# A change to a kernel

A Trainium2 kernel in raw Bass. Each change is traced through the code before it is run; then its result is given, and at the end why.

## The inputs

The reference program's inputs, by name, type and shape:

~~~text
x: float32 [6250, 256]
src: int32 [206250]
dst: int32 [206250]
L0_gnn_W: float32 [3, 256, 256]
L0_gnn_al: float32 [3, 8, 32]
L0_gnn_ar: float32 [3, 8, 32]
L0_gnn_b: float32 [3, 256]
L0_mix_Wqkv: float32 [1536, 256]
L0_mix_Wout: float32 [256, 512]
L0_mix_bout: float32 [256]
L0_ffn_router_w: float32 [8, 256]
L0_ffn_w1: float32 [8, 256, 256]
L0_ffn_b1: float32 [8, 256]
L0_ffn_w2: float32 [8, 256, 256]
L0_ffn_b2: float32 [8, 256]
~~~

## The kernel

This version passes the check below. Parts that the changes do not touch are left out, as marked.

~~~python
import concourse.bass as bass
from concourse import mybir
from contextlib import ExitStack
F32 = mybir.dt.float32
BF16 = mybir.dt.bfloat16
I32 = mybir.dt.int32
U32 = mybir.dt.uint32
ALU = mybir.AluOpType
ACT = mybir.ActivationFunctionType
AX = mybir.AxisListType
P = 128
NODES, FEAT = 6250, 256
EDGES = 2 * 100000 + NODES
HEADS, HD = 8, 32
LAYERS = 3
FC = FEAT // P
# ... lines 17 to 29 stand in the diff
EPS = 1e-5
MH, MD = 8, 64
INNER = MH * MD
PAIRS = INNER // P
EXPERTS = 8
def need(eng, sem, count):
    if not isinstance(count, int) or count > 0:
        eng.wait_ge(sem, count)
def steps(eng, total, unroll, step, tail=0):
# ... lines 39 to 46 left out
def uses(n, slot, slots):
    return (n - slot) // slots
def slot_total(total, slot, slots):
    return (total - 1 - slot) // slots + 1
def heads_of(ap, width):
    return ap.rearrange("p (h k) -> p h k", k=width)
def constants(nc, T):
    with ExitStack() as ctx:
        made = ctx.enter_context(nc.semaphore("const_made"))
        with nc.Block() as block:
            @block.gpsimd
            def _(pool):
                pool.memset(T.ident[:, :], 0.0).then_inc(made, 1)
                pool.wait_ge(made, 1)
                pool.affine_select(out=T.ident[:, :], in_=T.ident[:, :], compare_op=ALU.not_equal, fill=1.0,
                                   base=0, pattern=[[-1, P]], channel_multiplier=1).then_inc(made, 1)
                pool.iota(T.row[:, :], pattern=[[1, P]], base=0, channel_multiplier=0,
# ... lines 64 to 104 stand in the diff
                count = [0]
                def link(ins, name=None):
                    count[0] += 1
                    ins.then_inc(step, 1)
                    dve.wait_ge(step, count[0])
                    if name:
                        done[name] = count[0]
# ... lines 112 to 126 stand in the diff
                link(dve.memset(edge[:, 1:8], 0.0), "edge")
                dve.wait_ge(gathered, 2 * CH * 16)
                link(dve.tensor_copy(src_f[:, :, :], src_v[:, :, :]), "src_f")
                for c in range(CH):
                    link(dve.tensor_scalar(loc[:, c, :], dst_v[:, c, :], win_base[:, c:c + 1], None, ALU.add))
                link(dve.tensor_scalar(inside[:, :, :], loc[:, :, :], 0.0, None, ALU.is_ge))
# ... lines 133 to 140 stand in the diff
                link(dve.tensor_tensor(prev[:, :, :], key[:, :, :], prev[:, :, :], ALU.not_equal))
# ... lines 142 to 175 stand in the diff
                sp.wait_ge(dtab, 16)
# ... lines 177 to 195 stand in the diff
        k[0] += 1
        ins.then_inc(sem, 1)
        dve.wait_ge(sem, k[0])
    link(dve.tensor_copy(T.er3[:, :, 0, :], T.er[:, :, :]))
    link(dve.tensor_tensor(tmp, T.er[:, :, :], T.er3[:, :, 0, :], ALU.subtract))
# ... lines 201 to 203 left out
def weights(nc, T, W, al, ar, wkv_t):
    with ExitStack() as ctx:
        def sb(name, shape, dt=F32):
            return ctx.enter_context(nc.sbuf_tensor(name, shape, dt))
# ... lines 208 to 211 left out
        loaded = ctx.enter_context(nc.semaphore("w_loaded"))
        step = ctx.enter_context(nc.semaphore("w_step"))
        with nc.Block() as block:
            @block.sync
            def _(sp):
                sp.dma_start(w_in[:, :, :, :], W.rearrange("l (c p) n -> p l c n", p=P)).then_inc(loaded, 16)
                for j, a in enumerate((al, ar)):
                    sp.dma_start(a_in[:, j, :, :], a.rearrange("l h d -> l (h d)")[None, :, :]
                                 .to_broadcast([P, LAYERS, FEAT])).then_inc(loaded, 16)
                sp.dma_start(T.wkv[:, :, :], wkv_t.rearrange("(c p) n -> p c n", p=P)).then_inc(loaded, 16)
            @block.vector
            def _(dve):
                n = [0]
                def link(ins):
                    n[0] += 1
                    ins.then_inc(step, 1)
                    dve.wait_ge(step, n[0])
                dve.wait_ge(loaded, 64)
# ... lines 230 to 242 left out
def first_nodes(nc, T, x):
    with ExitStack() as ctx:
        def sb(name, shape, dt=F32):
            return ctx.enter_context(nc.sbuf_tensor(name, shape, dt))
        def sem(name):
            return ctx.enter_context(nc.semaphore(name))
        def ps(name, shape):
            return ctx.enter_context(nc.psum_tensor(name, shape, F32))
        S = 2
# ... lines 252 to 257 left out
        rows = sb("rows", [P, S, ROW])
# ... lines 259 to 267 left out
        row_ps = ps("row_ps", [P, EXT])
# ... lines 269 to 280 left out
                def step(n, u):
                    need(sp, xn_done, n - 1)
                    sp.dma_start(xs[:, u, :], x[bass.ds(n * P, P), :]).then_inc(x_in[u], 16)
# ... lines 284 to 286 left out
                def step(n, u):
                    need(pool, xt_done, n + 1)
                    pool.dma_start(T.xt_d[bass.ds(n * P, P), :], xt[:, u, :, :].rearrange("p c n -> p (c n)")
                                   ).then_inc(xt_stored[u], 16)
                    need(pool, row_out, n + 1)
                    pool.dma_start(T.rows_d[0][bass.ds(n * P, P), :], rows[:, u, :]).then_inc(row_stored[u], 16)
# ... lines 293 to 417 left out
def mix_matrix(nc, T, wq, wo_t):
    with ExitStack() as ctx:
        def sb(name, shape, dt=F32):
            return ctx.enter_context(nc.sbuf_tensor(name, shape, dt))
# ... lines 422 to 427 left out
        loaded, cleared, diag_done, a_done, a_out, g_done, g_out = [
            ctx.enter_context(nc.semaphore("m_" + s)) for s in
            ("loaded", "cleared", "diag", "a", "a_out", "g", "g_out")]
        with nc.Block() as block:
            @block.sync
            def _(sp):
                sp.dma_start(wq_sb[:, :, :], wq.rearrange("(q p) n -> p q n", p=P)).then_inc(loaded, 16)
                sp.dma_start(wo_sb[:, :, :], wo_t.rearrange("(q p) n -> p q n", p=P)).then_inc(loaded, 16)
            @block.vector
            def _(dve):
# ... lines 438 to 450 left out
            def _(pe):
                pe.wait_ge(loaded, 32)
# ... lines 453 to 457 left out
                for c in range(FC):
                    for q in range(PAIRS):
                        t = nc.tensor.matmul(g_ps[c][:, :], wq_sb[:, q, c * P:(c + 1) * P], a_sb[:, q, :],
                                             start=(q == 0), stop=(q == PAIRS - 1))
# ... lines 462 to 492 stand in the diff
        def _(sp):
            def step(n, u):
                need(sp, S.resc_made, N0 + n - GS + 1)
                sp.dma_start(S.loc_row[:, u, :], T.loc_d[bass.ds(n * BE, BE)][None, :].to_broadcast([P, BE])
                             ).then_inc(S.tables[u], 16)
                sp.dma_start(S.flags[:, u, :], T.flag_d[bass.ds(n * BE, BE + 1)][None, :]
                             .to_broadcast([HEADS, BE + 1])).then_inc(S.tables[u], 16)
            steps(sp, NB, GS, step, tail=1)
# ... lines 501 to 522 stand in the diff
                m, b = S.fwd[:, u % 2, :], S.bwd[:, u % 2, :]
                first = isinstance(n, int) and n == 0
                need(dve, S.e_t_ready, N0 + n + 1)
# ... lines 526 to 623 stand in the diff
                t.then_inc(S.er_ready, 1)
# ... lines 625 to 631 stand in the diff
            def turn_maxima(n, u):
                need(pe, S.below_ready, N0 + n)
# ... lines 634 to 688 stand in the diff
        self.drop = sb("drop", [HEADS, 1])
        self.drop_diag = sb("drop_diag", [HEADS, HEADS])
# ... lines 691 to 701 stand in the diff
        self.summed = sem("summed")
        self.hot_t_ready = sem("hot_t_ready")
        self.er_ready = sem("er_ready")
        self.er_summed = sem("er_summed")
        self.pre_ready = sem("pre_ready")
        self.e_ready = sem("e_ready")
        self.e_t_ready = sem("e_t_ready")
# ... lines 709 to 726 stand in the diff
            return ctx.enter_context(nc.sbuf_tensor(f"u{l}_{name}", shape, dt))
        def sem(name):
            return ctx.enter_context(nc.semaphore(f"u{l}_{name}"))
# ... lines 730 to 732 left out
        z = sb("z", [P, 2, FEAT])
        zt = sb("zt", [P, 2, FC, P])
# ... lines 735 to 741 stand in the diff
        stored = [sem("stored0"), sem("stored1")]
        with nc.Block() as block:
            @block.sync
            def _(sp):
                sp.dma_start(b_sb[:, :], bias[l:l + 1, :].to_broadcast([P, FEAT])).then_inc(loaded, 16)
                def step(n, u):
                    need(sp, row_out, n + 1)
                    sp.dma_start(T.rows_d[l + 1][bass.ds(n * P, P), :], rows[:, u, :]).then_inc(stored[u], 16)
                steps(sp, NT, 2, step)
                for u in range(2):
                    sp.wait_ge(stored[u], 16 * slot_total(NT, u, 2))
            @block.vector
            def _(dve):
                dve.wait_ge(loaded, 16)
                def step(n, u):
# ... lines 757 to 762 left out
                    dve.tensor_tensor(heads_of(y[:, u, :], HD), w[:, :, 0:HD],
                                      den[:, u, :].unsqueeze(2).to_broadcast([P, HEADS, HD]), ALU.mult).then_inc(div, 1)
                    need(dve, div, n + 1)
                    dve.tensor_tensor(y[:, u, :], y[:, u, :], b_sb[:, :], ALU.add).then_inc(biased, 1)
# ... lines 767 to 774 left out
            def _(act):
                def step(n, u):
                    need(act, turned, n + 1)
                    need(act, row_done, n - 1)
                    nc.scalar.activation(zt[:, u, :, :].rearrange("p c n -> p (c n)"), zt_ps[u][:, 0:FEAT],
                                         ACT.Copy).then_inc(zt_done, 1)
                    need(act, row_done, n + 1)
                    need(act, stored[u], 16 * uses(n, u, 2))
                    nc.scalar.activation(rows[:, u, :], row_ps[u][:, 0:ROW], ACT.Copy).then_inc(row_out, 1)
                    nc.scalar.activation(T.er_flat[:, bass.ds(n * HEADS, HEADS)], row_ps[u][:, ROW:EXT],
                                         ACT.Copy).then_inc(er_done, 1)
                steps(act, NT, 2, step)
            @block.tensor
            def _(pe):
                def step(n, u):
                    turn(n, u)
                    if not isinstance(n, int) or n > 0:
                        row(n - 1, 1 - u)
                def turn(n, u):
# ... lines 794 to 798 left out
                    t.then_inc(turned, 1)
                def row(n, u):
# ... lines 801 to 809 left out
            def _(pool):
                pool.wait_ge(div, NT)
                pool.memset(T.acc[:, :], 0.0).then_inc(S.acc_cleared, 1)
def feed_forward(nc, T, bias, x, bout, router_t, w1, b1, w2, b2, out):
    with ExitStack() as ctx:
        def sb(name, shape, dt=F32):
            return ctx.enter_context(nc.sbuf_tensor("f_" + name, shape, dt))
        def sem(name):
            return ctx.enter_context(nc.semaphore("f_" + name))
        def ps(name):
            return ctx.enter_context(nc.psum_tensor("f_" + name + "_ps", [P, 512], F32))
        w1_sb = sb("w1", [P, EXPERTS, FC, FEAT])
        w2_sb = sb("w2", [P, EXPERTS, FC, FEAT])
        b1_sb = sb("b1", [P, EXPERTS, FC])
        b2_sb = sb("b2", [EXPERTS, FEAT])
        rt_sb = sb("rt", [P, FC, EXPERTS])
        bias_sb = sb("bias", [P, FEAT])
# ... lines 827 to 855 left out
        stored = [sem("stored0"), sem("stored1")]
        x_in = [sem("x_in0"), sem("x_in1")]
        K = 23
        with nc.Block() as block:
# ... lines 860 to 870 left out
                def step(n, u):
                    need(sp, front, K * (n - 1))
                    sp.dma_start(xin[:, u, :], x[bass.ds(n * P, P), :]).then_inc(x_in[u], 16)
                    sp.dma_start(xt[:, u, :, :].rearrange("p c n -> p (c n)"), T.xt_d[bass.ds(n * P, P), :]
                                 ).then_inc(x_in[u], 16)
# ... lines 876 to 878 left out
                def step(n, u):
                    need(pool, added, EXPERTS * (n + 1))
                    k = NODES - (NT - 1) * P if isinstance(n, int) and n == NT - 1 else P
                    pool.dma_start(out[bass.ds(n * P, k), :], res[0:k, u, :]).then_inc(stored[u], 16)
# ... lines 883 to 889 left out
                    def link(ins, carry=False):
                        k[0] += 1
                        ins.then_inc(front, 1)
                        dve.wait_ge(front, K * n + k[0])
                        if carry:
                            dve.sem_inc(passed, 1)
# ... lines 896 to 949 left out
                def step(n, u):
                    begin(n, u)
                    for e in range(4):
                        expert(n, u, e)
                    if not isinstance(n, int) or n + 1 < NT:
                        before(n + 1, 1 - u)
                    for e in range(4, EXPERTS):
                        expert(n, u, e)
                steps(dve, NT, 2, step, tail=1)
            @block.scalar
            def _(act):
# ... lines 961 to 971 left out
                def expert(n, u, e):
                    k = EXPERTS * n + e
                    for j in range(FC):
# ... lines 975 to 977 left out
                        nc.scalar.activation(hid[:, e % 2, j, :], h_ps[j][:, 0:P], ACT.Gelu,
                                             bias=b1_sb[:, e, j:j + 1]).then_inc(gelu, 1)
                act.wait_ge(loaded, 80)
                before(0, 0)
                def step(n, u):
                    for e in range(4):
                        expert(n, u, e)
                    if not isinstance(n, int) or n + 1 < NT:
                        before(n + 1, 1 - u)
                    for e in range(4, EXPERTS):
                        expert(n, u, e)
                steps(act, NT, 2, step, tail=1)
            @block.tensor
            def _(pe):
                def before(n, u):
# ... lines 993 to 1003 left out
                    t.then_inc(turned, 1)
# ... lines 1005 to 1010 left out
                    nc.tensor.transpose(turn_ps[0:EXPERTS, FEAT:FEAT + P], comb[:, u, :],
                                        T.ident[:, :]).then_inc(comb_turned, 1)
# ... lines 1013 to 1032 left out
                pe.wait_ge(loaded, 80)
                before(0, 0)
                pe.wait_ge(w_in, 32)
                def step(n, u):
# ... lines 1037 to 1041 left out
                    if not isinstance(n, int) or n + 1 < NT:
                        before(n + 1, 1 - u)
                    for e in range(4, EXPERTS):
                        expand(n, u, e)
                        if e > 4:
                            contract(n, u, e - 1)
                    contract(n, u, EXPERTS - 1)
# ... lines 1049 to 1062 stand in the diff
            return ctx.enter_context(nc.sbuf_tensor(name, shape, dt))
# ... lines 1064 to 1080 stand in the diff
            weights(nc, T, W, al, ar, wkv_t)
            first_nodes(nc, T, x)
            mix_matrix(nc, T, wq, wo_t)
        T.acc = sb("acc", [P, NT * ROW])
# ... lines 1085 to 1091 left out
def kernel(x, src, dst, L0_gnn_W, L0_gnn_al, L0_gnn_ar, L0_gnn_b, L0_mix_Wqkv, L0_mix_Wout, L0_mix_bout,
           L0_ffn_router_w, L0_ffn_w1, L0_ffn_b1, L0_ffn_w2, L0_ffn_b2):
    import numpy as np
    import concourse.bacc as bacc
    from concourse.bass_utils import run_bass_kernel_spmd
    def laid(a):
        return np.ascontiguousarray(a)
# ... lines 1099 to 1112 stand in the diff
        "w1": laid(L0_ffn_w1), "b1": laid(L0_ffn_b1), "w2": laid(L0_ffn_w2), "b2": laid(L0_ffn_b2),
    }
    nc = bacc.Bacc("TRN2", target_bir_lowering=False, num_devices=1)
    arrays = {f"in_{k}": a for k, a in ins.items()}
    args = {k: nc.dram_tensor(f"in_{k}", a.shape, mybir.dt.from_np(a.dtype), kind="ExternalInput").ap()
            for k, a in ins.items()}
    out = nc.dram_tensor("out", (NODES, FEAT), F32, kind="ExternalOutput").ap()
    program(nc, out=out, **args)
    r = run_bass_kernel_spmd(nc, [arrays], core_ids=[0])
    return r.results[0]["out"]
~~~

## The check

Each version is built for the chip and then run in the instruction-level simulator with its race detector on. The run must end, and the outputs must be finite and agree with the reference within bounds. A version can fail by a data race, a semaphore race, a deadlock, NaN or inf, wrong values, a read of memory that it has not written, or a refusal by the build. The simulator fills memory that was never written with NaN and refuses most reads of bytes that still belong to an earlier tile.

## Change 1, to the kernel above

~~~diff
--- before.py
+++ after.py
@@ -17,13 +17,13 @@
 NT = -(-NODES // P)
 NODES_PAD = NT * P
 ET = -(-EDGES // P)
-BV = 8
-VISITS = -(-(ET + NT - 1) // BV) * BV
-NB = VISITS // BV
-TILES = VISITS - NT + 1
-CH = -(-VISITS // P)
+BT = 6
+BE = BT * P
+SLOTS = 4
+NB = -(-(-(-ET // BT) + NT - 1) // SLOTS) * SLOTS
+GROUPS = NB - NT + 1
+CH = -(-NB // P)
 VP = CH * P
-BE = BV * P
 ROW = HEADS * (HD + 1)
 EXT = ROW + HEADS
 NEG = -1.0e30
@@ -64,41 +64,42 @@
                           allow_small_or_imprecise_dtypes=True).then_inc(made, 1)
                 pool.iota(T.col[:, :], pattern=[[0, 1]], base=0, channel_multiplier=1,
                           allow_small_or_imprecise_dtypes=True).then_inc(made, 1)
-                pool.wait_ge(made, 4)
-def edge_tables(nc, T, dst_last, src_tiles, dst_tiles):
+                pool.memset(T.one[:, :], 1.0).then_inc(made, 1)
+                pool.wait_ge(made, 5)
+def edge_tables(nc, T, dst_last, src_groups, dst_groups):
     with ExitStack() as ctx:
         def sb(name, shape, dt=F32):
             return ctx.enter_context(nc.sbuf_tensor(name, shape, dt))
         def sem(name):
             return ctx.enter_context(nc.semaphore(name))
-        last = sb("last", [P, TILES], I32)
-        tile_no = sb("tile_no", [P, TILES], I32)
-        path = sb("path", [P, TILES])
-        below = sb("below", [P, TILES])
+        last = sb("last", [P, GROUPS], I32)
+        group_no = sb("group_no", [P, GROUPS], I32)
+        path = sb("path", [P, GROUPS])
+        below = sb("below", [P, GROUPS])
         visit_i = sb("visit_i", [P, CH], I32)
         visit = sb("visit", [P, CH])
-        tile_of = sb("tile_of", [P, CH])
-        tile_idx = sb("tile_idx", [P, CH], I32)
+        group_of = sb("group_of", [P, CH])
+        group_idx = sb("group_idx", [P, CH], I32)
         win_of = sb("win_of", [P, CH])
         win_i = sb("win_i", [P, CH], I32)
         win_base = sb("win_base", [P, CH])
-        src_v = sb("src_v", [P, CH, P], I32)
-        dst_v = sb("dst_v", [P, CH, P], I32)
-        src_f = sb("src_f", [P, CH, P])
-        loc = sb("loc", [P, CH, P])
-        inside = sb("inside", [P, CH, P])
-        locm = sb("locm", [P, CH, P])
-        locb = sb("locb", [P, CH, P], BF16)
-        key = sb("key", [P, CH, P])
-        prev = sb("prev", [P, CH, P])
+        src_v = sb("src_v", [P, CH, BE], I32)
+        dst_v = sb("dst_v", [P, CH, BE], I32)
+        src_f = sb("src_f", [P, CH, BE])
+        loc = sb("loc", [P, CH, BE])
+        inside = sb("inside", [P, CH, BE])
+        locm = sb("locm", [P, CH, BE])
+        locb = sb("locb", [P, CH, BE], BF16)
+        key = sb("key", [P, CH, BE])
+        prev = sb("prev", [P, CH, BE])
         edge = sb("edge", [1, 8])
         banks = [ctx.enter_context(nc.psum_tensor(f"tp{i}", [P, 512], F32)) for i in range(8)]
         loaded, iotas, step, gathered, turned, evacuated, stored, shifted, dtab = map(sem, (
             "tab_loaded", "tab_iotas", "tab_step", "tab_gathered", "tab_turned", "tab_evacuated",
             "tab_stored", "tab_shifted", "tab_dtab"))
-        groups = [(4 * g, min(4, CH - 4 * g)) for g in range(-(-CH // 4))]
-        NG = len(groups)
         done = {}
+        blocks = [(j, c) for j in range(BT) for c in range(CH)]
+        lots = [(w, blocks[i:i + 4]) for w in range(2) for i in range(0, len(blocks), 4)]
         with nc.Block() as block:
             @block.vector
             def _(dve):
@@ -112,15 +113,15 @@
                 dve.wait_ge(loaded, 16)
                 link(dve.tensor_scalar(last[:, :], last[:, :], 7, None, ALU.arith_shift_right))
                 dve.wait_ge(iotas, 2)
-                link(dve.tensor_tensor(path[:, :], last[:, :], tile_no[:, :], ALU.add))
+                link(dve.tensor_tensor(path[:, :], last[:, :], group_no[:, :], ALU.add))
                 link(dve.tensor_copy(visit[:, :], visit_i[:, :]))
                 for c in range(CH):
                     link(dve.tensor_scalar(below[:, :], path[:, :], visit[:, c:c + 1], None, ALU.is_lt, ALU.add,
-                                           accum_out=tile_of[:, c:c + 1]))
-                link(dve.tensor_tensor(win_of[:, :], visit[:, :], tile_of[:, :], ALU.subtract))
-                link(dve.tensor_scalar(tile_of[:, :], tile_of[:, :], float(TILES - 1), None, ALU.min))
+                                           accum_out=group_of[:, c:c + 1]))
+                link(dve.tensor_tensor(win_of[:, :], visit[:, :], group_of[:, :], ALU.subtract))
+                link(dve.tensor_scalar(group_of[:, :], group_of[:, :], float(GROUPS - 1), None, ALU.min))
                 link(dve.tensor_scalar(win_of[:, :], win_of[:, :], float(NT - 1), None, ALU.min))
-                link(dve.tensor_copy(tile_idx[:, :], tile_of[:, :]), "tile_idx")
+                link(dve.tensor_copy(group_idx[:, :], group_of[:, :]), "group_idx")
                 link(dve.tensor_copy(win_i[:, :], win_of[:, :]), "win")
                 link(dve.tensor_scalar(win_base[:, :], win_of[:, :], -float(P), None, ALU.mult))
                 link(dve.memset(edge[:, 0:1], -2.0))
@@ -133,8 +134,8 @@
                 link(dve.scalar_tensor_tensor(inside[:, :, :], loc[:, :, :], float(P - 1), inside[:, :, :],
                                               ALU.is_le, ALU.mult))
                 link(dve.scalar_tensor_tensor(locm[:, :, :], loc[:, :, :], 1.0, inside[:, :, :], ALU.add, ALU.mult))
-                link(dve.tensor_scalar(locm[:, :, :], locm[:, :, :], -1.0, None, ALU.add))
-                link(dve.tensor_copy(locb[:, :, :], locm[:, :, :]), "locm")
+                link(dve.tensor_scalar(locm[:, :, :], locm[:, :, :], -1.0, None, ALU.add), "locm")
+                link(dve.tensor_copy(locb[:, :, :], locm[:, :, :]), "locb")
                 link(dve.scalar_tensor_tensor(key[:, :, :], dst_v[:, :, :], 1.0, inside[:, :, :], ALU.add, ALU.mult))
                 link(dve.tensor_scalar(key[:, :, :], key[:, :, :], -1.0, None, ALU.add), "key")
                 dve.wait_ge(shifted, 16)
@@ -142,34 +143,37 @@
                 link(dve.tensor_scalar(prev[:, :, :], prev[:, :, :], NEG, None, ALU.mult), "flag")
             @block.gpsimd
             def _(pool):
-                pool.iota(tile_no[:, :], pattern=[[1, TILES]], base=0, channel_multiplier=0).then_inc(iotas, 1)
+                pool.iota(group_no[:, :], pattern=[[1, GROUPS]], base=0, channel_multiplier=0).then_inc(iotas, 1)
                 pool.iota(visit_i[:, :], pattern=[[P, CH]], base=0, channel_multiplier=1).then_inc(iotas, 1)
-                pool.wait_ge(step, done["tile_idx"])
+                pool.wait_ge(step, done["group_idx"])
                 for c in range(CH):
-                    for table, rows in ((src_v, src_tiles), (dst_v, dst_tiles)):
+                    for table, rows in ((src_v, src_groups), (dst_v, dst_groups)):
                         pool.indirect_dma_start(
                             table[:, c, :], None, rows,
-                            bass.IndirectOffsetOnAxis(ap=tile_idx[:, c:c + 1].bitcast(U32), axis=0),
+                            bass.IndirectOffsetOnAxis(ap=group_idx[:, c:c + 1].bitcast(U32), axis=0),
                         ).then_inc(gathered, 16)
             @block.tensor
             def _(pe):
-                for table, name, off in ((src_f, "src_f", 0), (locm, "locm", NG)):
-                    pe.wait_ge(step, done[name])
-                    for g, (c0, k) in enumerate(groups):
-                        for j in range(k):
-                            t = nc.tensor.transpose(banks[off + g][:, j * P:(j + 1) * P], table[:, c0 + j, :],
-                                                    T.ident[:, :])
-                        t.then_inc(turned, 1)
+                for i, (w, lot) in enumerate(lots):
+                    pe.wait_ge(step, done["locm" if w else "src_f"])
+                    if i >= 8:
+                        pe.wait_ge(evacuated, sum(len(lot) for _, lot in lots[:i - 7]))
+                    for k, (j, c) in enumerate(lot):
+                        t = nc.tensor.transpose(banks[i % 8][:, k * P:(k + 1) * P],
+                                                (locm if w else src_f)[:, c, j * P:(j + 1) * P], T.ident[:, :])
+                    t.then_inc(turned, 1)
             @block.scalar
             def _(act):
-                for off, out in ((0, T.src_t), (NG, T.loc_t)):
-                    for g, (c0, k) in enumerate(groups):
-                        act.wait_ge(turned, off + g + 1)
-                        nc.scalar.activation(out[:, c0 * P:(c0 + k) * P], banks[off + g][:, 0:k * P],
-                                             ACT.Copy).then_inc(evacuated, 1)
+                for i, (w, lot) in enumerate(lots):
+                    act.wait_ge(turned, i + 1)
+                    for k, (j, c) in enumerate(lot):
+                        out = (T.neg_loc if w else T.src_t)[:, c * P:(c + 1) * P, j]
+                        nc.scalar.activation(out, banks[i % 8][:, k * P:(k + 1) * P], ACT.Copy,
+                                             scale=-1.0 if w else 1.0).then_inc(evacuated, 1)
             @block.sync
             def _(sp):
-                sp.dma_start(last[:, :], dst_last[None, :].to_broadcast([P, TILES])).then_inc(loaded, 16)
+                by_visit = "(c p e) -> p c e"
+                sp.dma_start(last[:, :], dst_last[None, :].to_broadcast([P, GROUPS])).then_inc(loaded, 16)
                 sp.wait_ge(step, done["win"])
                 with nc.allow_non_contiguous_dma(reason="a table of one word per visit"):
                     sp.dma_start(T.win_d[:].rearrange("(c p) -> p c", p=P), win_i[:, :]).then_inc(dtab, 16)
@@ -177,19 +181,18 @@
                 sp.dma_start(T.win[0:1, :], T.win_d[:][None, :]).then_inc(dtab, 16)
                 sp.wait_ge(step, done["edge"])
                 sp.dma_start(T.key_d[0:1][None, :], edge[0:1, 0:1]).then_inc(stored, 16)
-                sp.dma_start(T.flag_d[VP * P:VP * P + 7][None, :], edge[0:1, 1:8]).then_inc(stored, 16)
-                sp.wait_ge(step, done["locm"])
-                sp.dma_start(T.loc_d[:].rearrange("(c p e) -> p c e", p=P, e=P), locb[:, :, :]).then_inc(stored, 16)
+                sp.dma_start(T.flag_d[VP * BE:VP * BE + 7][None, :], edge[0:1, 1:8]).then_inc(stored, 16)
+                sp.wait_ge(step, done["locb"])
+                sp.dma_start(T.loc_d[:].rearrange(by_visit, p=P, e=BE), locb[:, :, :]).then_inc(stored, 16)
                 sp.wait_ge(step, done["key"])
-                sp.dma_start(T.key_d[1:1 + VP * P].rearrange("(c p e) -> p c e", p=P, e=P),
-                             key[:, :, :]).then_inc(stored, 16)
+                sp.dma_start(T.key_d[1:1 + VP * BE].rearrange(by_visit, p=P, e=BE), key[:, :, :]).then_inc(stored, 16)
                 sp.wait_ge(stored, 64)
-                sp.dma_start(prev[:, :, :], T.key_d[0:VP * P].rearrange("(c p e) -> p c e", p=P, e=P)).then_inc(shifted, 16)
+                sp.dma_start(prev[:, :, :], T.key_d[0:VP * BE].rearrange(by_visit, p=P, e=BE)).then_inc(shifted, 16)
                 sp.wait_ge(step, done["flag"])
-                sp.dma_start(T.flag_d[0:VP * P].rearrange("(c p e) -> p c e", p=P, e=P), prev[:, :, :]).then_inc(stored, 16)
+                sp.dma_start(T.flag_d[0:VP * BE].rearrange(by_visit, p=P, e=BE), prev[:, :, :]).then_inc(stored, 16)
                 sp.wait_ge(stored, 80)
                 sp.wait_ge(dtab, 32)
-                sp.wait_ge(evacuated, 2 * NG)
+                sp.wait_ge(evacuated, 2 * len(blocks))
 def split_er(dve, T, tmp, sem, base):
     k = [base]
     def link(ins):
@@ -462,31 +465,30 @@
                     t.then_inc(g_done, 1)
 def edge_pass(nc, T, S, l):
     N0 = l * NB
-    GS = S.slots
+    GS = SLOTS
+    def landed(n, u):
+        return (NB // GS) * l + uses(n, u, GS) + 1
     with nc.Block() as block:
         @block.gpsimd
         def _(pool):
             def fetch_indices(n, u):
-                pool.tensor_copy(S.idx[:, u, :], T.src_t[:, bass.ds(n * BV, BV)]).then_inc(S.idx_ready, 1)
+                if not isinstance(n, int) or landed(n, u) > 1:
+                    need(pool, S.gathered[u], 16 * BT * (landed(n, u) - 1))
+                pool.tensor_copy(S.idx[:, u, :], T.src_t[:, bass.ds(n, 1), :].rearrange("p a j -> p (a j)")
+                                 ).then_inc(S.idx_ready, 1)
             if l == 0:
                 pool.memset(T.acc[:, :], 0.0).then_inc(S.acc_cleared, 1)
             fetch_indices(0, 0)
             def step(n, u):
-                need(pool, S.summed, BV * (N0 + n - GS + 1))
                 if not isinstance(n, int) or n + 1 < NB:
-                    nxt = (u + 1) % GS
-                    if isinstance(n, int) and n + 1 < GS:
-                        if l > 0:
-                            need(pool, S.gathered[nxt], 16 * BV * (NB // GS) * l)
-                    else:
-                        need(pool, S.gathered[nxt], 16 * BV * ((NB // GS) * l + (n + 1 - nxt) // GS))
-                    fetch_indices(n + 1, nxt)
+                    fetch_indices(n + 1, (u + 1) % GS)
+                need(pool, S.summed, N0 + n - GS + 1)
                 need(pool, S.idx_ready, N0 + n + 1)
                 pool.sem_inc(S.issuing, 1)
-                for v in range(BV):
+                for j in range(BT):
                     pool.indirect_dma_start(
-                        S.rows[:, u, v, :], None, T.rows_d[l],
-                        bass.IndirectOffsetOnAxis(ap=S.idx[:, u, v:v + 1].bitcast(U32), axis=0),
+                        S.rows[:, u, j, :], None, T.rows_d[l],
+                        bass.IndirectOffsetOnAxis(ap=S.idx[:, u, j:j + 1].bitcast(U32), axis=0),
                     ).then_inc(S.gathered[u], 16)
             steps(pool, NB, GS, step, tail=1)
         @block.sync
@@ -501,22 +503,22 @@
         @block.vector
         def _(dve):
             def one_hot_t(n, u):
-                need(dve, S.tables[u], 32 * ((NB // GS) * l + (n - u) // GS + 1))
+                need(dve, S.tables[u], 32 * landed(n, u))
                 need(dve, S.er_ready, N0 + n - 1)
                 dve.tensor_scalar(S.hot_t[:, u % 2, :], S.loc_row[:, u, :], T.col[:, 0:1], None,
                                   ALU.is_equal).then_inc(S.hot_t_ready, 1)
             def logits(n, u):
                 e = S.e[:, u % 2, :]
                 need(dve, S.er_ready, N0 + n + 1)
-                dve.tensor_reduce(S.er_e[:, :].rearrange("p (v h) -> p v h", h=HEADS).unsqueeze(3),
-                                  S.er_ps[:, 0:BV * 3 * HEADS].rearrange("p (v k h) -> p v h k", k=3, h=HEADS),
+                dve.tensor_reduce(heads_of(S.er_e[:, :], HEADS).unsqueeze(3),
+                                  S.er_ps[:, 0:BT * 3 * HEADS].rearrange("p (v k h) -> p v h k", k=3, h=HEADS),
                                   AX.X, ALU.add).then_inc(S.er_summed, 1)
                 need(dve, S.er_summed, N0 + n + 1)
-                need(dve, S.gathered[u], 16 * BV * ((NB // GS) * l + (n - u) // GS + 1))
-                need(dve, S.max_t_ready, N0 + n - 1)
+                need(dve, S.gathered[u], 16 * BT * landed(n, u))
+                need(dve, S.below_ready, N0 + n - 1)
                 el = S.rows[:, u, :, :].rearrange("p v (h k) -> p v h k", k=HD + 1)[:, :, :, HD]
-                dve.tensor_tensor(S.pre[:, :].rearrange("p (v h) -> p v h", h=HEADS), el,
-                                  S.er_e[:, :].rearrange("p (v h) -> p v h", h=HEADS), ALU.add).then_inc(S.pre_ready, 1)
+                dve.tensor_tensor(heads_of(S.pre[:, :], HEADS), el, heads_of(S.er_e[:, :], HEADS),
+                                  ALU.add).then_inc(S.pre_ready, 1)
                 need(dve, S.pre_ready, N0 + n + 1)
                 dve.scalar_tensor_tensor(e, S.pre[:, :], 0.2, S.pre[:, :], ALU.mult, ALU.max).then_inc(S.e_ready, 1)
             def maxima(n, u):
@@ -526,98 +528,101 @@
                 carry = S.fwd[:, 1 - u % 2, BE - 1:BE]
                 dve.tensor_tensor_scan(m, S.flags[:, u, 0:BE], S.e_ps[0:HEADS, :], NEG if first else carry,
                                        ALU.add, ALU.max).then_inc(S.fwd_ready, 1)
+                dve.tensor_scalar(S.goes_on[:, :], S.flags[:, u, 0:1], 0.0, None, ALU.is_equal).then_inc(S.flag_read, 1)
+                need(dve, S.resc_ready, N0 + n)
+                dve.tensor_tensor(S.hot0[:, :], T.row[0:HEADS, :], S.loc_row[0:HEADS, u, 0:1].to_broadcast([HEADS, P]),
+                                  ALU.is_equal).then_inc(S.hot0_ready, 1)
                 need(dve, S.fwd_ready, N0 + n + 1)
                 need(dve, S.max_t_ready, N0 + n - 1)
                 dve.tensor_tensor_scan(b[:, ::-1], S.flags[:, u, 1:BE + 1][:, ::-1], m[:, ::-1], NEG,
                                        ALU.add, ALU.max).then_inc(S.bwd_ready, 1)
-                dve.tensor_scalar(S.goes_on[:, :], S.flags[:, u, 0:1], 0.0, None, ALU.is_equal).then_inc(S.flag_read, 1)
-                need(dve, S.resc_ready, N0 + n)
-                dve.tensor_tensor(S.hot0[:, :], T.row[0:HEADS, :], S.loc_row[0:HEADS, u, 0:1].to_broadcast([HEADS, P]),
-                                  ALU.is_equal)
+            def drop_of(n, u):
+                b = S.bwd[:, u % 2, :]
+                first = isinstance(n, int) and n == 0
+                carry = b[:, 0:1] if first else S.fwd[:, 1 - u % 2, BE - 1:BE]
                 need(dve, S.bwd_ready, N0 + n + 1)
-                dve.tensor_tensor(S.drop[:, :], b[:, 0:1] if first else carry, b[:, 0:1],
-                                  ALU.subtract).then_inc(S.drop_ready, 1)
+                dve.tensor_tensor(S.drop[:, :], carry, b[:, 0:1], ALU.subtract).then_inc(S.drop_ready, 1)
                 need(dve, S.drop_ready, N0 + n + 1)
                 need(dve, S.flag_read, N0 + n + 1)
                 dve.tensor_scalar(S.drop_diag[:, :], T.ident[0:HEADS, 0:HEADS], S.drop[:, :], S.goes_on[:, :],
                                   ALU.mult, ALU.mult).then_inc(S.resc_made, 1)
-            def one_hot(n, u):
-                need(dve, S.summed, BV * (N0 + n - 1))
-                dve.tensor_tensor(S.hot[:, u % 2, :, :], T.row[:, :].unsqueeze(1).to_broadcast([P, BV, P]),
-                                  T.loc_t[:, bass.ds(n * BV, BV)].unsqueeze(2).to_broadcast([P, BV, P]),
-                                  ALU.is_equal).then_inc(S.hot_ready, 1)
             def below_max(n, u):
                 need(dve, S.max_t_ready, N0 + n + 1)
+                need(dve, S.exp_done, N0 + n - 1)
+                dve.tensor_tensor(S.below[:, u % 2, :], S.e[:, u % 2, :], S.max_ps[:, 0:BT * HEADS],
+                                  ALU.subtract).then_inc(S.below_ready, 1)
+            def add_up(n, u):
+                d = dve.value_load(T.win[0:1, bass.ds(n, 1)], min_val=0, max_val=NT - 1)
+                w = T.acc[:, bass.ds(d * ROW, ROW)]
                 need(dve, S.resc_exp, N0 + n + 1)
-                need(dve, S.weighted, N0 + n - 1)
-                dve.tensor_tensor(S.below[:, u % 2, :], S.e[:, u % 2, :], S.max_ps[:, 0:BV * HEADS],
-                                  ALU.subtract).then_inc(S.below_ready, 1)
-            def window(d):
-                return T.acc[:, bass.ds(d * ROW, ROW)]
-            def add_up(n, u):
-                for v in range(BV):
-                    d = dve.value_load(T.win[0:1, bass.ds(n * BV + v, 1)], min_val=0, max_val=NT - 1)
-                    need(dve, S.summed, BV * (N0 + n) + v + 1)
-                    need(dve, S.added, (BV + 1) * (N0 + n) + v + 1)
-                    dve.tensor_tensor(window(d), window(d), S.sum_ps[v % 4][:, 0:ROW], ALU.add).then_inc(S.added, 1)
-            def rescale(n, u):
-                d = dve.value_load(T.win[0:1, bass.ds(n * BV, 1)], min_val=0, max_val=NT - 1)
-                need(dve, S.resc_exp, N0 + n + 1)
-                need(dve, S.added, (BV + 1) * (N0 + n))
-                dve.tensor_tensor(heads_of(window(d), HD + 1), heads_of(window(d), HD + 1),
+                need(dve, S.added, 2 * (N0 + n))
+                dve.tensor_tensor(heads_of(w, HD + 1), heads_of(w, HD + 1),
                                   S.resc[:, u % 2, :].unsqueeze(2).to_broadcast([P, HEADS, HD + 1]),
                                   ALU.mult).then_inc(S.added, 1)
+                need(dve, S.summed, N0 + n + 1)
+                need(dve, S.added, 2 * (N0 + n) + 1)
+                dve.tensor_tensor(w, w, S.sum_ps[u % 2][:, 0:ROW], ALU.add).then_inc(S.added, 1)
             def weigh(n, u):
                 need(dve, S.exp_done, N0 + n + 1)
                 r = S.rows[:, u, :, :].rearrange("p v (h k) -> p (v h) k", k=HD + 1)
-                dve.tensor_tensor(r[:, :, 0:HD], r[:, :, 0:HD], r[:, :, HD:HD + 1].to_broadcast([P, BV * HEADS, HD]),
+                dve.tensor_tensor(r[:, :, 0:HD], r[:, :, 0:HD], r[:, :, HD:HD + 1].to_broadcast([P, BT * HEADS, HD]),
                                   ALU.mult).then_inc(S.weighted, 1)
-            if l == 0:
-                dve.wait_ge(S.acc_cleared, 1)
-            else:
-                dve.wait_ge(S.acc_cleared, l + 1)
+            dve.wait_ge(S.acc_cleared, l + 1)
             one_hot_t(0, 0)
             logits(0, 0)
             maxima(0, 0)
+            drop_of(0, 0)
             def step(n, u):
                 more = not isinstance(n, int) or n + 1 < NB
                 nxt = (u + 1) % GS
                 if more:
                     one_hot_t(n + 1, nxt)
-                one_hot(n, u)
                 below_max(n, u)
                 if not isinstance(n, int) or n > 0:
                     add_up(n - 1, (u - 1) % GS)
-                rescale(n, u)
                 if more:
                     logits(n + 1, nxt)
                 weigh(n, u)
                 if more:
                     maxima(n + 1, nxt)
+                    drop_of(n + 1, nxt)
             steps(dve, NB, GS, step, tail=1)
             add_up(NB - 1, GS - 1)
-            dve.wait_ge(S.added, (BV + 1) * (N0 + NB))
+            dve.wait_ge(S.added, 2 * (N0 + NB))
         @block.scalar
         def _(act):
-            def step(n, u):
+            def one_hot(n, u):
+                need(act, S.squares_read, N0 + n)
+                for j in range(BT):
+                    nc.scalar.activation(S.square[:, j, :], T.row[:, :], ACT.Square,
+                                         bias=T.neg_loc[:, bass.ds(n, 1), j]).then_inc(S.squared, 1)
+                need(act, S.squared, BT * (N0 + n + 1))
+                need(act, S.summed, N0 + n - 1)
+                nc.scalar.activation(S.hot[:, u % 2, :, :], S.square[:, :, :], ACT.Relu, scale=-1.0,
+                                     bias=T.one[:, 0:1]).then_inc(S.squares_read, 1)
+            def rescale(n, u):
+                need(act, S.resc_ready, N0 + n + 1)
+                need(act, S.added, 2 * (N0 + n - 2) + 1)
+                nc.scalar.activation(S.resc[:, u % 2, :], S.resc_ps[:, 0:HEADS], ACT.Exp).then_inc(S.resc_exp, 1)
+            def weights_of(n, u):
                 need(act, S.below_ready, N0 + n + 1)
                 w = S.rows[:, u, :, :].rearrange("p v (h k) -> p (v h) k", k=HD + 1)[:, :, HD]
                 nc.scalar.activation(w, S.below[:, u % 2, :], ACT.Exp).then_inc(S.exp_done, 1)
+            rescale(0, 0)
+            one_hot(0, 0)
+            def step(n, u):
+                weights_of(n, u)
                 if not isinstance(n, int) or n + 1 < NB:
+                    one_hot(n + 1, (u + 1) % GS)
                     rescale(n + 1, (u + 1) % GS)
-            def rescale(n, u):
-                need(act, S.max_t_ready, N0 + n + 1)
-                need(act, S.added, (BV + 1) * (N0 + n - 2) + 1)
-                nc.scalar.activation(S.resc[:, u % 2, :], S.resc_ps[:, 64:64 + HEADS], ACT.Exp).then_inc(S.resc_exp, 1)
-            rescale(0, 0)
             steps(act, NB, GS, step, tail=1)
         @block.tensor
         def _(pe):
             def er_by_edge(n, u):
+                d = pe.value_load(T.win[0:1, bass.ds(n, 1)], min_val=0, max_val=NT - 1)
                 need(pe, S.er_summed, N0 + n)
                 need(pe, S.hot_t_ready, N0 + n + 1)
-                for v in range(BV):
-                    d = pe.value_load(T.win[0:1, bass.ds(n * BV + v, 1)], min_val=0, max_val=NT - 1)
+                for v in range(BT):
                     t = nc.tensor.matmul(S.er_ps[:, v * 3 * HEADS:(v + 1) * 3 * HEADS],
                                          S.hot_t[:, u % 2, v * P:(v + 1) * P],
                                          T.er3_flat[:, bass.ds(d * 3 * HEADS, 3 * HEADS)], start=True, stop=True)
@@ -625,7 +630,7 @@
             def turn_logits(n, u):
                 need(pe, S.fwd_ready, N0 + n)
                 need(pe, S.e_ready, N0 + n + 1)
-                for v in range(BV):
+                for v in range(BT):
                     t = nc.tensor.transpose(S.e_ps[0:HEADS, v * P:(v + 1) * P],
                                             S.e[:, u % 2, v * HEADS:(v + 1) * HEADS], T.ident[:, :])
                 t.then_inc(S.e_t_ready, 1)
@@ -634,55 +639,53 @@
                 need(pe, S.resc_exp, N0 + n)
                 need(pe, S.bwd_ready, N0 + n + 1)
                 need(pe, S.resc_made, N0 + n + 1)
-                nc.tensor.matmul(S.resc_ps[:, 64:64 + HEADS], S.hot0[:, :], S.drop_diag[:, :], start=True,
+                nc.tensor.matmul(S.resc_ps[:, 0:HEADS], S.hot0[:, :], S.drop_diag[:, :], start=True,
                                  stop=True).then_inc(S.resc_ready, 1)
-                for v in range(BV):
+                for v in range(BT):
                     t = nc.tensor.transpose(S.max_ps[:, v * HEADS:(v + 1) * HEADS],
                                             S.bwd[:, u % 2, v * P:(v + 1) * P], T.ident[0:HEADS, 0:HEADS])
                 t.then_inc(S.max_t_ready, 1)
-            def sum_up(n, u, v0, v1):
-                if v0 == 0:
-                    need(pe, S.hot_ready, N0 + n + 1)
-                    need(pe, S.weighted, N0 + n + 1)
-                for v in range(v0, v1):
-                    need(pe, S.added, (BV + 1) * (N0 + n) + v - 4 + 2 if v >= 4 else (BV + 1) * (N0 + n - 1) + v + 4 + 2)
-                    nc.tensor.matmul(S.sum_ps[v % 4][:, 0:ROW], S.hot[:, u % 2, v, :], S.rows[:, u, v, :],
-                                     start=True, stop=True).then_inc(S.summed, 1)
+            def sum_up(n, u):
+                need(pe, S.squares_read, N0 + n + 1)
+                need(pe, S.weighted, N0 + n + 1)
+                need(pe, S.added, 2 * (N0 + n - 1))
+                for v in range(BT):
+                    t = nc.tensor.matmul(S.sum_ps[u % 2][:, 0:ROW], S.hot[:, u % 2, v, :], S.rows[:, u, v, :],
+                                         start=(v == 0), stop=(v == BT - 1))
+                t.then_inc(S.summed, 1)
             er_by_edge(0, 0)
             turn_logits(0, 0)
             turn_maxima(0, 0)
             def step(n, u):
                 more = not isinstance(n, int) or n + 1 < NB
-                before = not isinstance(n, int) or n > 0
                 nxt, prv = (u + 1) % GS, (u - 1) % GS
-                if before:
-                    sum_up(n - 1, prv, 0, 4)
                 if more:
                     er_by_edge(n + 1, nxt)
-                if before:
-                    sum_up(n - 1, prv, 4, BV)
                 if more:
                     turn_logits(n + 1, nxt)
+                sum_up(n, u)
+                if more:
                     turn_maxima(n + 1, nxt)
             steps(pe, NB, GS, step, tail=1)
-            sum_up(NB - 1, GS - 1, 0, BV)
 class EdgeBuffers:
     def __init__(self, nc, ctx):
         def sb(name, shape, dt=F32):
             return ctx.enter_context(nc.sbuf_tensor(name, shape, dt))
-        def ps(name, cols):
+        def ps(name, cols=512):
             return ctx.enter_context(nc.psum_tensor(name, [P, cols], F32))
-        self.slots = GS = 4
-        self.idx = sb("idx", [P, GS, BV], I32)
-        self.rows = sb("g_rows", [P, GS, BV, ROW])
-        self.loc_row = sb("loc_row", [P, GS, BE], BF16)
-        self.flags = sb("flags", [HEADS, GS, BE + 1])
+        def sem(name):
+            return ctx.enter_context(nc.semaphore("e_" + name))
+        self.idx = sb("idx", [P, SLOTS, BT], I32)
+        self.rows = sb("g_rows", [P, SLOTS, BT, ROW])
+        self.loc_row = sb("loc_row", [P, SLOTS, BE], BF16)
+        self.flags = sb("flags", [HEADS, SLOTS, BE + 1])
         self.hot_t = sb("hot_t", [P, 2, BE], BF16)
-        self.hot = sb("hot", [P, 2, BV, P])
-        self.er_e = sb("er_e", [P, BV * HEADS])
-        self.pre = sb("pre", [P, BV * HEADS])
-        self.e = sb("e", [P, 2, BV * HEADS])
-        self.below = sb("below_m", [P, 2, BV * HEADS])
+        self.square = sb("square", [P, BT, P])
+        self.hot = sb("hot", [P, 2, BT, P])
+        self.er_e = sb("er_e", [P, BT * HEADS])
+        self.pre = sb("pre", [P, BT * HEADS])
+        self.e = sb("e", [P, 2, BT * HEADS])
+        self.below = sb("below_m", [P, 2, BT * HEADS])
         self.fwd = sb("fwd", [HEADS, 2, BE])
         self.bwd = sb("bwd", [HEADS, 2, BE])
         self.goes_on = sb("goes_on", [HEADS, 1])
@@ -691,11 +694,10 @@
         self.hot0 = sb("hot0", [HEADS, P])
         self.resc = sb("resc", [P, 2, HEADS])
         self.e_ps = ps("e_ps", BE)
-        self.er_ps = ps("er_ps", 512)
-        self.max_ps = self.resc_ps = ps("max_ps", 512)
-        self.sum_ps = [ps(f"sum_ps{i}", 512) for i in range(4)]
-        def sem(name):
-            return ctx.enter_context(nc.semaphore("e_" + name))
+        self.er_ps = ps("er_ps")
+        self.max_ps = ps("max_ps")
+        self.resc_ps = ps("resc_ps")
+        self.sum_ps = [ps(f"sum_ps{i}") for i in range(2)]
         self.acc_cleared = sem("acc_cleared")
         self.idx_ready = sem("idx_ready")
         self.issuing = sem("issuing")
@@ -709,18 +711,20 @@
         self.fwd_ready = sem("fwd_ready")
         self.bwd_ready = sem("bwd_ready")
         self.flag_read = sem("flag_read")
+        self.hot0_ready = sem("hot0_ready")
         self.resc_ready = sem("resc_ready")
         self.drop_ready = sem("drop_ready")
         self.resc_made = sem("resc_made")
-        self.hot_ready = sem("hot_ready")
+        self.squared = sem("squared")
+        self.squares_read = sem("squares_read")
         self.max_t_ready = sem("max_t_ready")
         self.below_ready = sem("below_ready")
         self.weighted = sem("weighted")
         self.exp_done = sem("exp_done")
         self.resc_exp = sem("resc_exp")
         self.added = sem("added")
-        self.gathered = [ctx.enter_context(nc.semaphore(f"e_gathered{u}")) for u in range(GS)]
-        self.tables = [ctx.enter_context(nc.semaphore(f"e_tables{u}")) for u in range(GS)]
+        self.gathered = [sem(f"gathered{u}") for u in range(SLOTS)]
+        self.tables = [sem(f"tables{u}") for u in range(SLOTS)]
 def next_nodes(nc, T, S, l, bias):
     with ExitStack() as ctx:
         def sb(name, shape, dt=F32):
@@ -735,7 +739,7 @@
         rows = sb("rows", [P, 2, ROW])
         tmp = sb("tmp", [P, NT, HEADS])
         zt_ps = [S.sum_ps[0], S.sum_ps[1]]
-        row_ps = [S.sum_ps[2], S.sum_ps[3]]
+        row_ps = [S.er_ps, S.max_ps]
         loaded, den1, den2, div, biased, leaky, turned, zt_done, row_done, row_out, er_done, split = map(sem, (
             "loaded", "den1", "den2", "div", "biased", "leaky", "turned", "zt", "row", "row_out", "er",
             "split"))
@@ -1049,14 +1053,14 @@
                 steps(pe, NT, 2, step, tail=1)
 class Shared:
     pass
-def program(nc, x, src_tiles, dst_tiles, dst_last, W, al, ar, b, wkv_t, wq, wo_t, bout, router_t, w1, b1, w2, b2,
+def program(nc, x, src_groups, dst_groups, dst_last, W, al, ar, b, wkv_t, wq, wo_t, bout, router_t, w1, b1, w2, b2,
             out):
     T = Shared()
     T.rows_d = [nc.dram_tensor(f"rows{l}_d", (NODES_PAD, ROW), F32, kind="Internal").ap() for l in range(LAYERS)]
     T.xt_d = nc.dram_tensor("xt_d", (NODES_PAD, FEAT), F32, kind="Internal").ap()
-    T.loc_d = nc.dram_tensor("loc_d", (VP * P,), BF16, kind="Internal").ap()
-    T.flag_d = nc.dram_tensor("flag_d", (VP * P + 8,), F32, kind="Internal").ap()
-    T.key_d = nc.dram_tensor("key_d", (VP * P + 8,), F32, kind="Internal").ap()
+    T.loc_d = nc.dram_tensor("loc_d", (VP * BE,), BF16, kind="Internal").ap()
+    T.flag_d = nc.dram_tensor("flag_d", (VP * BE + 8,), F32, kind="Internal").ap()
+    T.key_d = nc.dram_tensor("key_d", (VP * BE + 8,), F32, kind="Internal").ap()
     T.win_d = nc.dram_tensor("win_d", (VP,), I32, kind="Internal").ap()
     with ExitStack() as ctx:
         def sb(name, shape, dt=F32):
@@ -1064,17 +1068,18 @@
         T.ident = sb("ident", [P, P])
         T.row = sb("row", [P, P])
         T.col = sb("col", [P, 1])
+        T.one = sb("one", [P, 1])
         T.wext = sb("wext", [P, LAYERS, FC, EXT])
         T.mixw = sb("mixw", [P, FC, FEAT])
         T.er = sb("er", [P, NT, HEADS])
         T.er_flat = T.er[:, :, :].rearrange("p t h -> p (t h)")
         T.er3 = sb("er3", [P, NT, 3, HEADS], BF16)
         T.er3_flat = T.er3[:, :, :, :].rearrange("p t k h -> p (t k h)")
-        T.src_t = sb("src_t", [P, VP], I32)
-        T.loc_t = sb("loc_t", [P, VP])
+        T.src_t = sb("src_t", [P, VP, BT], I32)
+        T.neg_loc = sb("neg_loc", [P, VP, BT])
         T.win = sb("win", [1, VP], I32)
         constants(nc, T)
-        edge_tables(nc, T, dst_last, src_tiles, dst_tiles)
+        edge_tables(nc, T, dst_last, src_groups, dst_groups)
         with ExitStack() as early:
             T.wkv = early.enter_context(nc.sbuf_tensor("wkv", [P, FC, 2 * INNER], F32))
             T.dots = early.enter_context(nc.sbuf_tensor("dots", [P, PAIRS * P], F32))
@@ -1099,14 +1104,14 @@
     x, src, dst = np.asarray(x), np.asarray(src), np.asarray(dst)
     x_pad = np.zeros((NODES_PAD, FEAT), x.dtype)
     x_pad[:NODES] = x
-    src_tiles = np.zeros((TILES * P,), src.dtype)
-    src_tiles[:EDGES] = src
-    dst_tiles = np.full((TILES * P,), NODES_PAD - 1, dst.dtype)
-    dst_tiles[:EDGES] = dst
-    src_tiles, dst_tiles = src_tiles.reshape(TILES, P), dst_tiles.reshape(TILES, P)
+    src_groups = np.zeros((GROUPS * BE,), src.dtype)
+    src_groups[:EDGES] = src
+    dst_groups = np.full((GROUPS * BE,), NODES_PAD - 1, dst.dtype)
+    dst_groups[:EDGES] = dst
+    src_groups, dst_groups = src_groups.reshape(GROUPS, BE), dst_groups.reshape(GROUPS, BE)
     wqkv = np.asarray(L0_mix_Wqkv)
     ins = {
-        "x": x_pad, "src_tiles": src_tiles, "dst_tiles": dst_tiles, "dst_last": laid(dst_tiles[:, P - 1]),
+        "x": x_pad, "src_groups": src_groups, "dst_groups": dst_groups, "dst_last": laid(dst_groups[:, BE - 1]),
         "W": laid(L0_gnn_W), "al": laid(L0_gnn_al), "ar": laid(L0_gnn_ar), "b": laid(L0_gnn_b),
         "wkv_t": laid(wqkv[INNER:].T), "wq": laid(wqkv[:INNER]), "wo_t": laid(np.asarray(L0_mix_Wout).T),
         "bout": laid(L0_mix_bout), "router_t": laid(np.asarray(L0_ffn_router_w).T),
~~~

### Trace

1. The diff in order.
- Constants: BV goes; BT=6, BE=768, SLOTS=4, new NB, GROUPS, CH.
- `constants`: a fifth `made` increment for `T.one`.
- `edge_tables`: tables become [P, CH, BE]; 8 PSUM banks are used in `lots`; outputs are `T.src_t` and `T.neg_loc`, [P, VP, BT].
- `edge_pass`: one window per batch; the hot matrix moves from VectorE to ScalarE (`square`, `squared`, `squares_read`); `drop_of` is split off; sums accumulate over six matmuls in `sum_ps[u % 2]`; `added` steps by 2.
- `EdgeBuffers`: `e_ps` has 768 columns, `resc_ps` its own tensor, two `sum_ps`.
- `next_nodes`: `row_ps` becomes `er_ps`, `max_ps`.
- `program`, `kernel`: sizes and host arrays.

2. Sizes. NT=49, ET=ceil(206250/128)=1612, ceil(1612/6)=269, 269+48=317, rounded to NB=320. GROUPS=272, CH=3, VP=384. Does every group and window fit? The path of group 271 is 48+271=319, and visit 319 has 271 smaller paths, hence group 271, window 48. Visits 320 to 383 clamp and are never run. The host pads 272*768=208896 edges.

3. Tables. `blocks` has 18 entries, so each half gives lots of 4,4,4,4,2: ten lots. Lot 8 reuses bank 0 and waits for `evacuated` >= 4, exactly lot 0's four copies; lot 9 waits for 8. ScalarE issues copies in lot order after `turned` >= i+1. The final wait, 2*18=36, equals the copies made. `done["locm"]` is recorded before `locb`, and nothing rewrites `locm` afterwards. The output slice `[:, c*P:(c+1)*P, j]` takes [edge, visit] from a transposed [visit, edge] block: right orientation.

4. DRAM tables. `stored` gets the edge key, edge flag, `loc_d` and `key_d`: 64 before the shifted read, 80 at the end. The edge flag is at VP*BE, just past the main flag store; no overlap. The last `flags` load reads 319*768 through +768, inside the array.

5. Space. `src_t` and `neg_loc` grow by 2560 bytes each, while `win` [1, VP] drops from 6656 to 1536 bytes, reserved on all partitions. `rows` shrinks from 33792 to 25344 bytes, more than `square` (3072) adds. Growth is not a concern. The table scratch is eight times 9216 plus small ones, far below 208 KiB.

6. PSUM. `e_ps` is 3072 bytes, formerly 4096. Does `er_ps` then start mid-bank? If tensors are rounded to banks, the count is 2+1+1+1+2=7 of 8. If they are packed, `sum_ps0` would begin at 9216, and its 1056 bytes would cross 10240. The Trainium skill does not say how this allocator rounds; the printed code only shows `row_ps` of 272 columns allocated elsewhere, with unseen neighbours. This remains open. Inside `e_ps`, transpose v=4 starts at column 512, so no transpose crosses a bank.

7. Gather side. `landed(n,u)` is 80l+(n-u)//4+1. Fetching n=4 in slot 0 waits for `gathered[0]` >= 96, all six gathers of batch 0, before overwriting its indices. Batch 4's gathers then wait for `summed` >= 1, so the rows of batch 0 are consumed. Layer 1, n=0: 96*80=7680, all of layer 0. No later gather can raise the same semaphore before VectorE's exact wait passes, since slot reuse needs `summed`.

8. VectorE buffers. `logits(n)` overwrites `e[u%2]` after `below_ready` >= N0+n-1, meaning `below_max(n-2)` ended; that one had waited for `max_t_ready`, behind the transpose of `e` on TensorE, whose matmuls complete in order per the Trainium skill's TensorE page. `below_max(n)` waits `exp_done` >= N0+n-1, so the slot's old reader finished. `bwd` waits `max_t_ready` >= N0+n-1.

9. `hot0_ready` is incremented but nobody waits on it. Does TensorE read `hot0` too early? The reader waits `resc_made` N0+n+1. On VectorE, `hot0` precedes the backward scan; `drop_of` then waits `bwd_ready`, issues `drop`, waits `drop_ready`, and only then issues `drop_diag`. The vector queue is strict FIFO per the Trainium skill, which also says the next op starts after the pipe empties, and two further waited instructions lie between. The same chain protects the `loc_row` and `flags` reload. Overwrite of `hot0` waits `resc_ready` N0+n, the previous matmul.

10. Drop. `carry` is `fwd[1-u%2]` column 767, written by batch n-1 and untouched until `maxima(n+1)`. For n=0, carry is `b` itself, giving zero. A first edge outside the window has loc -1, so `hot0` is all zero and the factor exp(0)=1. Only one window lives in a batch, so one rescale suffices.

11. ScalarE hot matrix. `square` = (row-loc)^2, then Relu(1-square): 1 at equality, 0 otherwise; loc=-1 gives at least 1, hence 0. Bias `T.neg_loc[:, ds(n,1), j]` is [P,1] fp32, legal as a pointer; `T.one` was written before `made` >= 5. `squared` >= 6(N0+n+1) orders the Relu; `squares_read` >= N0+n protects `square`; `summed` >= N0+n-1 protects `hot[u%2]`.

12. Sums. `sum_up(n)` waits `squares_read`, `weighted`, and `added` >= 2(N0+n-1), so batch n-2 left `sum_ps[u%2]`. Start is set only at v=0 and the chain owns its tensor. `add_up(n)` does rescale at 2(N0+n), then add after 2(N0+n)+1. `resc` slot reuse waits 2(N0+n-2)+1, the multiply of n-2. Zero rows of `hot` meet finite weights: the maximum includes each edge's own value, so exp is at most 1.

13. Deadlock. At a middle step n: TensorE `er(n+1)` needs `logits(n)`; VectorE `below_max(n)` needs `turn_maxima(n)`, issued in the preceding step; `add_up(n-1)` needs `sum_up(n-1)`, issued before that. ScalarE `weights_of(n)` follows `below_max(n)`; `weigh(n)` then frees `sum_up(n)`; `maxima(n+1)` and `drop_of(n+1)` need `turn_logits(n+1)`, ahead of `sum_up(n)` on TensorE. `turn_maxima(n+1)` needs `rescale(n)`, issued before `weights_of(n)`. Gathers for n+1 need only `sum_up(n-3)`. The first trip skips nonpositive waits; the last runs `add_up(319)` and waits for 2(N0+320), exactly the total.

14. `next_nodes` uses 272 columns of `er_ps` and `max_ps`, each 512 wide, and `sum_ps` 0 and 1. `acc_cleared` reaches l+1: one in layer 0, one more per `next_nodes`.

15. Weighing. No certain fault was found. The riskiest new access is the ScalarE write of `hot` and `square` across batches, closed by `need(act, S.summed, N0 + n - 1)` and `need(act, S.squares_read, N0 + n)`. The remaining doubt is the placement of the 1.5-bank `e_ps`, which would show as a bank conflict or refusal if tensors were packed. The forecast is a pass.

Verdict before the run: it passes the check (chance of passing: 76 in 100).

### Result

The version passed the check.

## Why change 1 passed

A near version failed with a semaphore race:

~~~text
SemaphoreRace: PE (I-199) waits for semaphore $106 tab_evacuated >= 4, which can be met by Activation (I-210) (incremented it to 1), Activation (I-211) (incremented it to 2), Activation (I-212) (incremented it to 3), Activation (I-213) (incremented it to 4) and also by Activation (I-210) (incremented it to 1), Activation (I-211) (incremented it to 2), Activation (I-232) (incremented it to 20): on hardware the wait may pass after either.
~~~

From that version to this one:

~~~diff
--- before.py
+++ after.py
@@ -158,5 +158,5 @@
                     pe.wait_ge(step, done["locm" if w else "src_f"])
                     if i >= 8:
-                        pe.wait_ge(evacuated, 4 * (i - 8) + len(lots[i - 8][1]))
+                        pe.wait_ge(evacuated, sum(len(lot) for _, lot in lots[:i - 7]))
                     for k, (j, c) in enumerate(lot):
                         t = nc.tensor.transpose(banks[i % 8][:, k * P:(k + 1) * P],
@@ -171,6 +171,4 @@
                         nc.scalar.activation(out, banks[i % 8][:, k * P:(k + 1) * P], ACT.Copy,
                                              scale=-1.0 if w else 1.0).then_inc(evacuated, 1)
-                    if len(lot) < 4:
-                        act.sem_inc(evacuated, 4 - len(lot))
             @block.sync
             def _(sp):
@@ -195,5 +193,5 @@
                 sp.wait_ge(stored, 80)
                 sp.wait_ge(dtab, 32)
-                sp.wait_ge(evacuated, 4 * len(lots))
+                sp.wait_ge(evacuated, 2 * len(blocks))
 def split_er(dve, T, tmp, sem, base):
     k = [base]
~~~

The likeliest breaking place is the reuse of PSUM banks in `edge_tables`. Lot 8 writes bank 0 again, after lot 0's four copies have read it. The line that keeps it right is `pe.wait_ge(evacuated, sum(len(lot) for _, lot in lots[:i - 7]))`, which gives 4 for lot 8 and 8 for lot 9. Every increment of `evacuated` is now attached to a copy. ScalarE is strict FIFO, as the PSUM page of the Trainium skill says, so 4 means lot 0's copies.

The near version waited for the same 4 and 8. It differed by `act.sem_inc(evacuated, 4 - len(lot))` after a two-block lot. Lots of 4, 4, 4, 4, 2 make 18 copies; adding 2 gives 20, so I-232, "incremented it to 20", is that `sem_inc`. With I-210 and I-211 it also makes 4, which only an increment of 2 can do.

The deciding rule comes from the message and the PSUM page: a standalone increment waits only for dispatch, not completion. The message says hardware may pass either way. The skill's ScalarE queue depth of 8 sits badly with that, since 16 copies would have to be outstanding; not run on a chip. The final wait moved from 40 to 36 to match.

The trace in hindsight. The forecast was right. Step 3 decided it: waits of 4 and 8, and 36 equal to the copies made. It leaned on issue order, "ScalarE issues copies in lot order", and did not say that every increment rides on a copy completing in order. Step 15 ranked `hot` and `square` as riskiest instead, closed by lines that do hold.

Step 13 is false in "Gathers for n+1 need only sum_up(n-3)": `need(pool, S.idx_ready, N0 + n + 1)` also gates them, and `fetch_indices` waits for `gathered`. The conclusion stands, since those waits rest on earlier gathers.

Step 9 is too broad in "the next op starts after the pipe empties": the VectorE page adds that an op that is not held starts earlier and that the flush is no data-visibility fence. Its conclusion rests on the in-order queue and the waits on `bwd_ready` and `drop_ready`.

Step 6 left the allocator's rounding open; the pass shows only that the check found no fault there, not how tensors are placed or what the chip does.

To carry over. When a change makes a semaphore count uneven batches, check that each increment it counts is attached to the engine instruction whose completion matters, and that waits sum real batch lengths; a padding `sem_inc` on the same engine can meet an earlier wait, unless it is ordered after that wait or after the increments that the wait counted.
